# A change to a kernel

A Trainium2 kernel in raw Bass. Each change is traced through the code before it is run; then its result is given, and at the end why.

## The inputs

The reference program's inputs, by name, type and shape:

~~~text
x: float32 [625, 1024]
src: int32 [20000]
dst: int32 [20000]
edge_type_2: int32 [20000]
edge_type_8: int32 [20000]
L0_gnn_ln_weight: float32 [1024]
L0_gnn_W_rel: float32 [2, 1024, 286]
L0_gnn_W_root: float32 [1024, 286]
L0_gnn_conv_bias: float32 [286]
L0_gnn_wo_weight: float32 [286, 1024]
L1_gnn_weight: float32 [8, 1024, 1024]
L1_gnn_root: float32 [1024, 1024]
L1_gnn_bias: float32 [1024]
L1_gnn_w_gate: float32 [2048, 1024]
L1_gnn_b_gate: float32 [1024]
~~~

## The kernel

This version passes the check below. Parts that the changes do not touch are left out, as marked.

~~~python
from contextlib import ExitStack
import concourse.bass as bass
from concourse import mybir
ALU = mybir.AluOpType
ACT = mybir.ActivationFunctionType
AX = mybir.AxisListType
F32 = mybir.dt.float32
F16 = mybir.dt.float16
I32 = mybir.dt.int32
RMAX = bass.bass_isa.ReduceOp.max
P = 128
NODES, D = 625, 1024
NT = -(-NODES // P)
NPAD = NT * P
TAIL = NODES - (NT - 1) * P
DC = D // P
HALF = D // 2
# ... lines 18 to 20 left out
R0, R1 = 2, 8
# ... lines 22 to 28 left out
WCOLS = WIN * (R0 + R1)
# ... lines 30 to 40 left out
X_GAIN = 2.0 ** 9
PROD_GAIN = 2.0 ** -17
EPS_RMS, EPS_LN = 1e-6, 1e-5
U_W0, U_WO, U_ROOT, U_REL = 0, 1, 2, 4
F3 = (1 + R0) * F
FH = F3 // 2
U_GX = U_REL + 2 * R1
U_GU = U_GX + 2
UNITS = U_GU + 2
def build(nc, x_d, src_d, dst_d, t2_d, t8_d, lnw_d, wrel_d, wroot_d, cb_d, wo_d,
          w1_d, root_d, b1_d, wg_d, bg_d, out_d):
    with ExitStack() as ctx:
        def sb(name, shape, dt):
            return ctx.enter_context(nc.sbuf_tensor(name, shape, dt))
        def ps(name, shape, dt):
            return ctx.enter_context(nc.psum_tensor(name, shape, dt))
        def sem(name):
            return ctx.enter_context(nc.semaphore(name))
        x = sb("x", [P, NT, D], F32)
        u_mem = sb("u_mem", [P, NT * D], F32)
        xT = sb("xT", [P, 2, DC, NPAD], F16)
        stage = sb("stage", [P, 2, DC * HALF], F32)
        wsplit = sb("wsplit", [P, 2, 2, DC * HALF], F16)
        p_mem = sb("p_mem", [P, 2 * NT * HALF], F32)
        c_mem = sb("c_mem", [P, R1 * NT * NPAD], F16)
        vec = sb("vec", [P, D], F32)
        convb = sb("convb", [P, F], F32)
        ident = sb("ident", [P, P], F32)
        iota_src = sb("iota_src", [P, NPAD], F16)
        iota_win = sb("iota_win", [P, WCOLS], F16)
        win_base = sb("win_base", [P, NWIN], F32)
        keyT = sb("keyT", [EC, CH, 3], F32)
        ones = sb("ones", [P, 1], F16)
        eps = sb("eps", [P, 3], F32)
# ... lines 75 to 81 stand in the diff
        am = sb("am", [P, 2], F32)
        ar = sb("ar", [P, 2], F32)
        lnmax = sb("lnmax", [P, 1], F32)
        rowmax = sb("rowmax", [P, 2, NT], F32)
        ss = sb("ss", [P, NT], F32)
        std = sb("std", [P, 3, NT], F32)
        rstd = sb("rstd", [P, 3, NT], F32)
        stats = sb("stats", [P, 2, NT, 2, 6], F32)
        mv = sb("mv", [P, 2, NT, 2], F32)
        coef0 = sb("coef0", [P, R0, NT], F32)
        coef = sb("coef", [P, NT], F32)
        cy = sb("cy", [P, NT], F32)
        cz = sb("cz", [P, 2, NT], F32)
        ci = sb("ci", [P, 4], F32)
        shift = sb("shift", [P, NT], F32)
        u = u_mem[:, :].rearrange("p (t d) -> p t d", t=NT)
        w_cnt = R0 * NT * NPAD // 2
        cnt2 = u_mem[:, 0:w_cnt].bitcast(F16).rearrange("p (r s n) -> p r s n", r=R0, s=NT)
        acc0 = u_mem[:, w_cnt:w_cnt + NT * FPAD].rearrange("p (t f) -> p t f", t=NT)
        cnt8 = c_mem[:, :].rearrange("p (r s n) -> p r s n", r=R1, s=NT)
        us = c_mem[:, 0:2 * NT * D].bitcast(F32).rearrange("p (t d) -> p t d", t=NT)
        uT = c_mem[:, 2 * NT * D:4 * NT * D].rearrange("p (a c n) -> p a c n", a=2, c=DC)
        gate_land = c_mem[:, 4 * NT * D:4 * NT * D + DC * HALF]
# ... lines 105 to 112 left out
        w_q = NT * R0 * F // 2
        q_part = [st_mem[:, a * w_q:(a + 1) * w_q].bitcast(F16).rearrange("p (s f) -> p s f", s=NT) for a in range(2)]
        root_stage = xT[:, :, :, :].rearrange("p a c n -> p (a c n)")[:, 0:2 * DC * HALF].bitcast(F32)
        wo_at = 2 * DC * HALF - FC * D
# ... lines 117 to 121 left out
        w_p = NT * HALF
        p_part = [[p_mem[:, s * w_p + a * w_p // 2:s * w_p + (a + 1) * w_p // 2].bitcast(F16).rearrange(
            "p (t f) -> p t f", t=NT) for a in range(2)] for s in range(2)]
        zx = [p_mem[:, s * w_p:(s + 1) * w_p].rearrange("p (t f) -> p t f", t=NT) for s in range(2)]
# ... lines 126 to 131 left out
        sc_f, rows_f, lnsc_f = sc[:, :, :].bitcast(F32), rows[:, :, :, :].bitcast(F32), lnsc[:, :].bitcast(F32)
        psP = ps("psP", [P, NT, 512], F32)
        psA = ps("psA", [P, 2, 512], F32)
        psC = ps("psC", [P, 512], F32)
# ... lines 136 to 151 left out
        keyT_ready = sem("keyT_ready")
        bounds_ready = sem("bounds_ready")
        bounds_max = sem("bounds_max")
        table_ready = sem("table_ready")
        onehot_free = sem("onehot_free")
        onehot_ready = sem("onehot_ready")
        chunk_ready = sem("chunk_ready")
        win_counted = sem("win_counted")
        counts_padded = sem("counts_padded")
# ... lines 161 to 167 stand in the diff
        turned = sem("turned")
        turned_hi = sem("turned_hi")
        turned_split = sem("turned_split")
        wsum_ready = sem("wsum_ready")
        max_ready = sem("max_ready")
        scale_step = sem("scale_step")
        whi_ready = sem("whi_ready")
        wlo_ready = sem("wlo_ready")
        w_used = sem("w_used")
# ... lines 177 to 197 left out
        p_full = sem("p_full")
        p_hi = sem("p_hi")
        p_done = sem("p_done")
        coef_ready = sem("coef_ready")
# ... lines 202 to 204 left out
        us_ready = sem("us_ready")
        tanh_ready = sem("tanh_ready")
        z_full = sem("z_full")
        z_done = sem("z_done")
        out_ready = sem("out_ready")
        out_stored = sem("out_stored")
        block = ctx.enter_context(nc.Block())
        def unit_weights(i, slot):
            st, hi, lo = flat_weights(i, slot)
            c = FC if i == U_WO else DC
            return [v.rearrange("p (c f) -> p c f", c=c) for v in (st, hi, lo)]
        def flat_weights(i, slot):
            n = DC * F3 if i == U_W0 else FC * D if i == U_WO else DC * HALF
            if i == U_W0:
                return st_mem[:, 0:n], sp_mem[:, 0:n], sp_mem[:, n:2 * n]
            st = st_mem[:, wo_at:wo_at + n] if i == U_WO else root_stage if i == U_ROOT else stage[:, slot, :]
            return st, wsplit[:, slot, 0, 0:n], wsplit[:, slot, 1, 0:n]
        def scale_col(i, slot):
            return i if i <= U_WO else 2 + slot
        def blocks_of(t):
            k = AHEAD
            for n in BLOCKS:
                yield [(t * sum(BLOCKS) + (k + m), (k + m) % 2) for m in range(n)]
                k += n
        def by_twos(engine, j0, j1, window):
            if j1 - j0 > 3:
                with engine.Fori(0, (j1 - j0) // 2) as it:
                    for b in range(2):
                        window(2 * it + (j0 + b), (j0 + b) % 2)
# ... lines 234 to 239 stand in the diff
        @block.sync
        def _(sp):
            for a, v in enumerate((src_d, dst_d, t8_d, t2_d)):
                sp.dma_start(edges[:, a, :, :], v.rearrange("(h p e) -> p h e", p=CP, e=EC)).then_inc(edges_loaded, 16)
            sp.dma_start(x[:, 0:NT - 1, :], x_d[0:(NT - 1) * P, :].rearrange("(t p) d -> p t d", p=P)).then_inc(x_loaded, 16)
            sp.wait_ge(x_padded, 1)
            sp.dma_start(x[0:TAIL, NT - 1, :], x_d[(NT - 1) * P:NODES, :]).then_inc(x_loaded, 16)
            sp.dma_start(vec[:, :], lnw_d.partition_broadcast(P)).then_inc(lnw_loaded, 16)
            def by_chunk(v):
# ... lines 249 to 255 left out
            def load(i, slot, src):
                sp.wait_ge(wlo_ready, i - 1)
                sp.dma_start(unit_weights(REL, slot)[0], src).then_inc(stage_full[slot], 16)
            sp.wait_ge(wlo_ready, 1)
            sp.wait_ge(wo_padded, 1)
            st_wo = unit_weights(U_WO, 1)[0]
            sp.dma_start(st_wo[:, 0:FC - 1, :], by_chunk(wo_d[0:(FC - 1) * P, :])).then_inc(stage_full[1], 16)
            sp.dma_start(st_wo[0:F - (FC - 1) * P, FC - 1, :], wo_d[(FC - 1) * P:F, :]).then_inc(wo_tail_loaded, 16)
            sp.wait_ge(w_used, 1)
            sp.dma_start(unit_weights(U_ROOT, 0)[0], by_chunk(root_d[:, 0:HALF])).then_inc(stage_full[0], 16)
            load(U_ROOT + 1, 1, by_chunk(root_d[:, HALF:D]))
            sp.wait_ge(agg0_full, NT * R0)
            w1_v = w1_d.rearrange("r (c p) f -> p (r c) f", p=P)
            with sp.Fori(0, R1) as r:
                for h in range(2):
                    load(U_REL + 2 * r + h, h, w1_v[:, bass.ts(r, DC), h * HALF:(h + 1) * HALF])
            sp.wait_ge(p_done, 2 * NT)
            sp.dma_start(vec[:, :], bg_d.partition_broadcast(P)).then_inc(gate_bias_loaded, 16)
            for k, top in ((U_GX, D), (U_GU, 0)):
                for h in range(2):
                    load(k + h, h, by_chunk(wg_d[top:top + D, h * HALF:(h + 1) * HALF]))
            for t in range(NT):
                n = P if t < NT - 1 else TAIL
                sp.wait_ge(out_ready, t + 1)
# ... lines 280 to 282 left out
        def _(pool):
# ... lines 284 to 295 left out
            nc.gpsimd.iota(iota_win[:, 0:WIN * R1].rearrange("p (w r) -> p w r", r=R1), pattern=[[16, WIN], [1, R1]],
                           base=0, **loose).then_inc(consts_ready, 1)
            nc.gpsimd.iota(iota_win[:, WIN * R1:WCOLS].rearrange("p (w r) -> p w r", r=R0), pattern=[[16, WIN], [1, R0]],
# ... lines 299 to 304 left out
            nc.gpsimd.memset(cnt8[:, :, :, NPAD - WPAD:NPAD], 0.0).then_inc(counts_padded, 1)
# ... lines 306 to 309 left out
            def unit_max(i, slot):
                pool.wait_ge(wsum_ready, i + 1)
                pool.sem_inc(pool_turns, 1)
# ... lines 313 to 315 left out
            nc.gpsimd.memset(unit_weights(U_WO, 1)[0][:, FC - 1, :], 0.0).then_inc(wo_padded, 1)
            unit_max(U_WO, 1)
# ... lines 318 to 321 left out
        def _(act):
# ... lines 323 to 325 left out
            act.wait_ge(sumsq_ready, NT)
            act.wait_ge(consts_ready, 12)
            nc.scalar.activation(std[:, 0, :], ss[:, :], ACT.Sqrt, bias=eps[:, 0:1], scale=1.0 / D).then_inc(rms_std_ready, 1)
            def split_hi(k, t, dst, gain):
                if k == 1:
                    act.wait_ge(wlo_ready, U_ROOT + 1)
                for g in range(2):
                    n = 2 * NT * k + 2 * t + g
                    act.wait_ge(turned, n + 1)
# ... lines 335 to 359 stand in the diff
            def copy_window(j, b):
                for bank, s0, s1 in ((2 * b, 0, 3), (2 * b + 1, 3, NT)):
                    w = psP[:, bank, 0:(s1 - s0) * WCOLS].rearrange("p (s k) -> p s k", k=WCOLS)
                    w8 = w[:, :, 0:WIN * R1].rearrange("p s (w r) -> p s r w", r=R1)
                    w2 = w[:, :, WIN * R1:WCOLS].rearrange("p s (w r) -> p s r w", r=R0)
                    o8 = cnt8[:, :, s0:s1, bass.ts(j, WIN)].rearrange("p r s w -> p s r w")
                    o2 = cnt2[:, :, s0:s1, bass.ts(j, WIN)].rearrange("p r s w -> p s r w")
                    nc.scalar.activation(o8, w8, ACT.Copy)
                    last = nc.scalar.activation(o2, w2, ACT.Copy)
# ... lines 369 to 381 left out
            def q_high(t, h):
                act.wait_ge(q_full, 2 * t + h + 1)
                src, cols = ((psA[:, 0, F:FH], slice(0, FH - F)), (psA[:, 1, 0:FH], slice(FH - F, F3 - F)))[h]
                nc.scalar.activation(q_part[0][:, t, cols], src, ACT.Copy, scale=PROD_GAIN).then_inc(q_hi, 1)
            split_hi(0, 0, xT, 1.0)
            copy_windows(0, 1)
            split_hi(0, 1, xT, 1.0)
            split_hi(0, 2, xT, 1.0)
            copy_windows(1, 2)
            split_hi(0, 3, xT, 1.0)
            split_hi(0, 4, xT, 1.0)
            weight_sum(U_W0, 0, 48)
            copy_windows(2, 4)
            weight_hi(U_W0, 0)
# ... lines 396 to 405 left out
            def copy_tiles(copy):
# ... lines 407 to 409 left out
                weight_sum(U_WO, 1, slot_load(U_WO))
# ... lines 411 to 415 left out
            weight_hi(U_WO, 1)
            def elu_exponential(t):
                act.wait_ge(agg0_done, R0 * t + R0)
# ... lines 419 to 427 left out
            weight_sum(U_ROOT, 0, slot_load(U_ROOT))
# ... lines 429 to 431 left out
            weight_hi(U_ROOT, 0)
            y_high(4)
            def ln_deviation(k, t):
                act.wait_ge(ln_var[k], t + 1)
                nc.scalar.activation(std[:, 1 + k, t:t + 1], mv[:, k, t, 1:2], ACT.Sqrt, bias=eps[:, 1:2]).then_inc(ln_std[k], 1)
            def x1_apply(t):
                act.wait_ge(ln_factors, 2 * t + 2)
                nc.scalar.activation(x[:, t, :], x[:, t, :], ACT.Identity, bias=shift[:, t:t + 1],
                                     scale=rstd[:, 1, t:t + 1]).then_inc(x1_ready, 1)
            for t in range(NT):
                ln_deviation(0, t)
# ... lines 443 to 448 stand in the diff
                for t in tiles:
                    act.wait_ge(p_full, NT * (i - U_ROOT) + t + 1)
# ... lines 451 to 458 stand in the diff
                weight_sum(i + 1, 1 - slot, loads, REL)
                p_high(i, slot, range(0, 2), first)
                weight_hi(i + 1, 1 - slot, shape_of=REL)
                p_high(i, slot, range(2, NT), first)
            rel_step(U_REL, 0, slot_load(U_REL + 1), first=True)
            rel_step(U_REL + 1, 1, slot_load(U_REL + 2), first=True)
            rel_step(U_REL + 2, 0, slot_load(U_REL + 3))
            with act.Fori(0, R1 - 2) as k:
                for s in range(2):
                    rel_step(U_REL + 3 + 2 * k + s, 1 - s, slot_load(U_REL + 4 + s) + 16 * k)
            rel_step(U_GX - 1, 1, slot_load(U_GX))
            weight_sum(U_GX + 1, 1, slot_load(U_GX + 1))
            weight_hi(U_GX + 1, 1)
            weight_sum(U_GU, 0, slot_load(U_GU))
# ... lines 473 to 486 stand in the diff
                ln_deviation(1, t)
        @block.tensor
        def _(pe):
            pe.wait_ge(consts_ready, 1)
            pe.wait_ge(keys_ready, 5)
            for a in range(3):
                for h in range(2):
                    last = nc.tensor.transpose(psC[0:EC, (2 * a + h) * CP:(2 * a + h + 1) * CP], ekey[:, a, h, :], ident[0:CP, 0:CP])
            last.then_inc(keys_turned, 1)
            def turn(k, t, src, ready):
                pe.wait_ge(ready, t + 1)
                for g in range(2):
                    n = 2 * NT * k + 2 * t + g
                    if n >= 2:
                        pe.wait_ge(turned_split, n - 1)
                    for c in range(4):
                        last = nc.tensor.transpose(psA[:, g, c * P:(c + 1) * P],
                                                   src[:, t, (4 * g + c) * P:(4 * g + c + 1) * P], ident[:, :])
                    last.then_inc(turned, 1)
            pe.wait_ge(table_ready, 1)
            most_chunks = pe.value_load(most[0:1, 0:1], min_val=1, max_val=CH)
            def count_chunk(b, src, win, first):
                for s in range(NT):
                    col = (s % 3) * WCOLS
                    last = nc.tensor.matmul(psP[:, 2 * b + s // 3, col:col + WCOLS], src[:, s * P:(s + 1) * P], win,
                                            start=(first and s % 3 == 0), stop=False, skip_group_check=True)
                return last
            def count_pair(b, slot, first):
                count_chunk(b, ring_src[:, slot, 0, :], ring_win[:, slot, 0, :], first)
# ... lines 516 to 536 left out
            def product(out, lhs, i, slot, t, cols, part=None):
                _, hi, lo = unit_weights(i, slot)
                chunks = FC if i == U_WO else DC
                for c in part or range(chunks):
                    for a, w, first in ((0, hi, c == 0), (0, lo, False), (1, hi, False)):
                        last = nc.tensor.matmul(out, lhs[:, a, c, bass.ts(t, P)], w[:, c, cols],
                                                start=first, stop=(c == chunks - 1 and a == 1))
                return last
            def weights_ready(i):
                pe.wait_ge(whi_ready, i + 1)
                pe.wait_ge(wlo_ready, i + 1)
            def count_tile(t, count):
                for n, windows in enumerate(blocks_of(t)):
# ... lines 550 to 554 left out
                    if n == 0:
                        weights_ready(U_W0)
                        pe.wait_ge(turned_split, 2 * NT)
                    last = product(psA[:, h, 0:FH], xT, U_W0, 0, t, slice(h * FH, (h + 1) * FH),
# ... lines 559 to 561 left out
            turn(0, 0, xs, xs_ready)
            count_windows(0, 1)
            turn(0, 1, xs, xs_ready)
            turn(0, 2, xs, xs_ready)
            count_windows(1, 2)
            turn(0, 3, xs, xs_ready)
            turn(0, 4, xs, xs_ready)
            count_windows(2, AHEAD)
            with pe.If(most_chunks <= MEET):
                with pe.Fori(0, NT) as t:
                    count_tile(t, count_few)
            with pe.Else():
                with pe.Fori(0, NT) as t:
                    count_tile(t, count_any)
            degrees = psC[:, 0:(R1 + R0) * NT].rearrange("p (r t) -> p r t", t=NT)
            def degree(r, counts):
                for t in range(NT):
                    for s in range(NT):
# ... lines 580 to 585 stand in the diff
            for r in range(R0):
                last = degree(R1 + r, cnt2[:, r, :, :])
            last.then_inc(deg0_full, 1)
            pe.wait_ge(q_full, 2 * NT)
            pe.sem_inc(w_used, 1)
            pe.wait_ge(q_done, 3 * NT + 3)
            def aggregate0(t):
                for r in range(R0):
                    n = R0 * t + r
                    if n >= 3:
                        pe.wait_ge(agg0_done, n - 2)
                    for s in range(NT):
                        for a in range(2):
                            last = nc.tensor.matmul(psP[:, 2 + n % 3, 0:F], cnt2[:, r, s, t * P:(t + 1) * P],
# ... lines 600 to 609 left out
            def wo_product(t):
                if t == 0:
                    weights_ready(U_WO)
                else:
                    pe.wait_ge(agg0_done, NT * R0)
                pe.wait_ge(y_hi, t + 1)
                pe.wait_ge(y_lo, t + 1)
                for n in range(2 * t, 2 * t + 2):
                    if n >= NT:
                        pe.wait_ge(wo_added, n - NT + 1)
                    product(psP[:, n % NT, :], yT, U_WO, 1, t, slice(n % 2 * HALF, (n % 2 + 1) * HALF)).then_inc(wo_full, 1)
            def tile_product(i, slot, t, first=False):
# ... lines 622 to 630 stand in the diff
                pe.wait_ge(wo_added, NT + t + 1)
                pe.wait_ge(turned_split, 2 * NT + 2 * t + 2)
                tile_product(U_ROOT, 0, t, first=True)
            for t in range(NT - 1):
                aggregate0(t)
# ... lines 636 to 641 stand in the diff
            wo_product(1)
            turn_y(4)
            wo_product(2)
            pe.wait_ge(y_lo, NT)
            turn(1, 0, x, x1_ready)
            wo_product(3)
            wo_product(4)
# ... lines 649 to 665 stand in the diff
                    if not (first and t < 2):
                        pe.wait_ge(agg_done, NT * j + t - 1)
                    for s in range(NT):
                        for a in range(2):
# ... lines 670 to 714 stand in the diff
            def step(ins):
                steps[0] += 1
                ins.then_inc(dve_steps, 1)
                dve.wait_ge(dve_steps, steps[0])
            ts, stt, tt = nc.vector.tensor_scalar, nc.vector.scalar_tensor_tensor, nc.vector.tensor_tensor
            def exponents(dst, bits, least=EXP_LEAST):
                return (lambda: ts(dst[0], bits, EXP_MASK, None, ALU.bitwise_and),
                        lambda: ts(dst[1], dst[0], float(least * EXP_ONE), None, ALU.max),
                        lambda: ts(dst[2], dst[1], -1.0, float((254 + TOP) * EXP_ONE), ALU.mult, ALU.add),
                        lambda: ts(dst[3], dst[1], float(TOP * EXP_ONE), None, ALU.subtract))
# ... lines 725 to 735 left out
            stt(ekey[:, 1, :, :], edges[:, 1, :, :], 16.0, edges[:, 2, :, :], ALU.mult, ALU.add).then_inc(keys_ready, 1)
            stt(ekey[:, 2, :, :], edges[:, 1, :, :], 16.0, edges[:, 3, :, :], ALU.mult, ALU.add).then_inc(keys_ready, 1)
# ... lines 738 to 740 left out
            step(ts(ctmp[:, 4, :], ctmp[:, 2, :], 16.0, 16.0 * (WIN - 1), ALU.mult, ALU.subtract))
            step(ts(ctmp[:, 5, :], ctmp[:, 3, :], 16.0, None, ALU.mult))
            dve.wait_ge(consts_ready, 12)
            base = win_base[0:CP, :]
            for h in range(2):
                step(ts(wtmp[:, h, :], base, ctmp[:, 5, h:h + 1], None, ALU.is_le))
                step(stt(wtmp[:, 2 + h, :], base, ctmp[:, 4, h:h + 1], wtmp[:, h, :], ALU.is_ge, ALU.mult))
                step(ts(wtmp[:, 4 + h, :], wtmp[:, 2 + h, :], ctmp[:, 0, h:h + 1], None, ALU.mult))
                step(ts(wtmp[:, 6 + h, :], wtmp[:, 2 + h, :], ctmp[:, 1, h:h + 1], None, ALU.mult))
# ... lines 750 to 752 left out
            nc.vector.tensor_copy(keyT[:, :, :].rearrange("p k a -> p a k"),
                                  psC[0:EC, 0:3 * CH].rearrange("p (a k) -> p a k", a=3)).then_inc(keyT_ready, 1)
# ... lines 755 to 757 left out
            step(ts(row(12), row(10), -1.0, 200.0, ALU.mult, ALU.add))
            step(tt(row(13), row(11), row(12), ALU.subtract))
            pairs_i = wtmp[0:1, 14, :].bitcast(I32)
            step(ts(pairs_i, row(13), 0.5, 0.25, ALU.mult, ALU.add))
            step(ts(row(15), pairs_i, float(PAIRS), None, ALU.max))
            step(ts(row(16), row(15), -2.0, float(CH), ALU.mult, ALU.add))
            step(nc.vector.tensor_tensor_scan(row(17), row(22), row(15), 0.0, ALU.mult, ALU.add))
# ... lines 765 to 768 left out
            step(ts(table[:, :, 4], row(12), float(CH - MEET), None, ALU.min))
# ... lines 770 to 773 left out
            step(ts(vec[:, :], vec[:, :], lnsc_f[:, 2:3], LN_GAIN, ALU.mult, ALU.mult))
            def split_lo(k, t, dst, gain):
                for g in range(2):
                    n = 2 * NT * k + 2 * t + g
                    dve.wait_ge(turned_hi, n + 1)
                    hi = dst[:, 0, 4 * g:4 * g + 4, t * P:(t + 1) * P]
                    lo = dst[:, 1, 4 * g:4 * g + 4, t * P:(t + 1) * P]
                    stt(lo, psA[:, g, :].rearrange("p (c n) -> p c n", c=4), gain, hi,
                        ALU.mult, ALU.subtract).then_inc(turned_split, 1)
            def unit_scale(i, slot, shape_of=None):
                j = shape_of if shape_of is not None else i
                c = scale_col(j, slot)
                dve.wait_ge(max_ready, i + 1)
                for k, f in enumerate(exponents([sc[:, c, a:a + 1] for a in range(4)], ar[:, slot:slot + 1].bitcast(I32))):
                    if k in (1, 2):
                        dve.wait_ge(scale_step, 4 * i + k)
                    f().then_inc(scale_step, 1)
            def unit_lo(i, slot, shape_of=None):
                j = shape_of if shape_of is not None else i
                st, hi, lo = flat_weights(j, slot)
                dve.wait_ge(whi_ready, i + 1)
                stt(lo, st, sc_f[:, scale_col(j, slot), 2:3], hi, ALU.mult, ALU.subtract).then_inc(wlo_ready, 1)
            dve.sem_inc(onehot_free, RING)
            dve.sem_inc(win_counted, 2)
            dve.sem_inc(win_free, 2)
            dve.sem_inc(q_done, 3)
# ... lines 800 to 802 left out
            win8 = iota_win[0:EC, 0:WIN * R1]
            win2 = iota_win[0:EC, WIN * R1:WCOLS]
            def onehot_few(j, b):
                chunk = dve.value_load(table[0:1, j, 4:5], min_val=0, max_val=CH - MEET)
                wb = win_base[0:EC, bass.ts(j, 1)]
                dve.wait_ge(win_counted, j + 1)
                for a, w, cols in ((1, win8, slice(0, WIN * R1)), (2, win2, slice(WIN * R1, WCOLS))):
                    n = w.shape[1]
                    stt(oh_win[:, b, :, cols], w.unsqueeze(1).broadcast_to([EC, MEET, n]), wb,
                        keyT[:, bass.ds(chunk, MEET), a:a + 1].broadcast_to([EC, MEET, n]), ALU.add, ALU.is_equal)
                for k in range(MEET):
                    ts(oh_src[:, b, k, :], iota_src[0:EC, :], keyT[:, chunk + k, 0:1], None,
                       ALU.is_equal).then_inc(chunk_ready, 1)
            def onehot_any(j, b):
# ... lines 817 to 819 left out
                with dve.Fori(0, pairs) as p:
# ... lines 821 to 823 left out
                    wb = win_base[0:EC, bass.ts(j, 1)]
                    for e in range(2):
                        k = (chunk + 2 * p).with_bounds(min_val=0, max_val=CH - 2) + e
                        ts(ring_src[:, slot, e, :], iota_src[0:EC, :], keyT[:, k, 0:1], None, ALU.is_equal)
                        ts(ring_win[:, slot, e, 0:WIN * R1], win8, wb, keyT[:, k, 1:2], ALU.add, ALU.is_equal)
                        last = ts(ring_win[:, slot, e, WIN * R1:WCOLS], win2, wb, keyT[:, k, 2:3],
                                  ALU.add, ALU.is_equal)
# ... lines 831 to 836 left out
            def first_sums(t, h):
                dve.wait_ge(q_hi, 2 * t + (h + 1))
                if h == 0:
                    stt(acc0[:, t, 0:F], psA[:, 0, 0:F], ci[:, 0:1], convb[:, :], ALU.mult, ALU.add).then_inc(q_done, 1)
                src, cols = ((psA[:, 0, F:FH], slice(0, FH - F)), (psA[:, 1, 0:FH], slice(FH - F, F3 - F)))[h]
                stt(q_part[1][:, t, cols], src, PROD_GAIN, q_part[0][:, t, cols], ALU.mult, ALU.subtract).then_inc(q_done, 1)
            onehot_windows(0, 1)
            dve.wait_ge(rms_std_ready, 1)
            step(nc.vector.reciprocal(rstd[:, 0, :], std[:, 0, :]))
            for t in range(NT):
                stt(xs[:, t, :], x[:, t, :], rstd[:, 0, t:t + 1], vec[:, :], ALU.mult, ALU.mult).then_inc(xs_ready, 1)
            split_lo(0, 0, xT, 1.0)
            split_lo(0, 1, xT, 1.0)
            onehot_windows(1, 2)
            split_lo(0, 2, xT, 1.0)
            split_lo(0, 3, xT, 1.0)
            onehot_windows(2, 3)
            split_lo(0, 4, xT, 1.0)
            onehot_windows(3, 5)
            unit_scale(U_W0, 0)
            onehot_windows(5, FIRST)
            unit_lo(U_W0, 0)
            dve.wait_ge(wlo_ready, 1)
            nc.vector.memset(acc0[:, :, F:FPAD], 0.0).then_inc(acc_padded, 1)
            step(tt(ci[:, 0:1], sc_f[:, U_W0, 3:4], lnsc_f[:, 3:4], ALU.mult))
            step(ts(ci[:, 1:2], ci[:, 0:1], 1.0 / (LN_GAIN * PROD_GAIN), None, ALU.mult))
            step(ts(ci[:, 0:1], ci[:, 0:1], 1.0 / LN_GAIN, None, ALU.mult))
            dve.wait_ge(convb_loaded, 16)
            step(ts(convb[:, :], convb[:, :], 1.0, None, ALU.add))
            def onehot_tile(t, onehots, first=False):
                for n, windows in enumerate(blocks_of(t)):
                    if not (first and n == 0):
                        for j, b in windows:
                            onehots(j, b)
                    if n == 0 and not first:
# ... lines 872 to 874 left out
            def onehot_tiles(onehots):
                onehot_tile(0, onehots, first=True)
# ... lines 877 to 883 left out
            unit_scale(U_WO, 1)
            dve.wait_ge(deg0_full, 1)
            rc0 = rcnt0[:, :, :].rearrange("p r t -> p (r t)")
            step(ts(rc0, psC[:, R1 * NT:(R1 + R0) * NT], 1.0, None, ALU.max))
            step(nc.vector.reciprocal(rc0, rc0))
            step(ts(coef0[:, :, :].rearrange("p r t -> p (r t)"), rc0, ci[:, 1:2], None, ALU.mult))
            dve.wait_ge(acc_padded, 1)
            dve.wait_ge(q_done, 3 * NT + 3)
            def agg0_add(t):
                for r in range(R0):
                    n = R0 * t + r
# ... lines 895 to 897 left out
                    stt(acc0[:, t, 0:F], psP[:, 2 + n % 3, 0:F], coef0[:, r, t:t + 1], acc0[:, t, 0:F],
                        ALU.mult, ALU.add).then_inc(agg0_done, 1)
            def elu_end(t0, t1):
                for t in range(t0, t1):
                    dve.wait_ge(elu_exp, t + 1)
                    stt(acc0[:, t, 0:F], elu_tmp[:, t, :], 1.0, acc0[:, t, 0:F], ALU.min, ALU.max).then_inc(elu_done, 1)
# ... lines 904 to 906 left out
                for t in range(t0, t1):
                    ts(acc0[:, t, 0:F], acc0[:, t, 0:F], -1.0, rows_f[:, 0, 2, t:t + 1], ALU.add, ALU.mult).then_inc(y_ready, 1)
                ts(cy[:, t0:t1], rows_f[:, 0, 3, t0:t1], sc_f[:, U_WO, 3:4], None, ALU.mult).then_inc(cy_ready, 1)
# ... lines 910 to 918 left out
            unit_lo(U_WO, 1)
# ... lines 920 to 923 left out
            unit_scale(U_ROOT, 0)
# ... lines 925 to 927 left out
            def norm_stats(k, t, h):
                step(nc.vector.bn_stats(stats[:, k, t, h, :], x[:, t, h * HALF:(h + 1) * HALF]))
            def norm_var(k, t):
                nc.vector.bn_aggr(mv[:, k, t, :], stats[:, k, t, :, :].rearrange("p h s -> p (h s)")).then_inc(ln_var[k], 1)
            def norm_reciprocal(k, t):
                dve.wait_ge(ln_std[k], t + 1)
                dve.wait_ge(ln_var[k], t + 1)
                return nc.vector.reciprocal(rstd[:, 1 + k, t:t + 1], std[:, 1 + k, t:t + 1])
            def norm_apply(k, t, ready):
                step(norm_reciprocal(k, t))
                ts(x[:, t, :], x[:, t, :], mv[:, k, t, 0:1], rstd[:, 1 + k, t:t + 1], ALU.subtract, ALU.mult).then_inc(ready, 1)
            dve.wait_ge(x_doubled, NT)
            for t in range(NT):
                for h in range(2):
                    n = 2 * t + h
                    dve.wait_ge(wo_full, n + 1)
                    xv = x[:, t, h * HALF:(h + 1) * HALF]
                    dve.wait_ge(cy_ready, t // 2 + 1)
                    stt(xv, psP[:, n % NT, :], cy[:, t:t + 1], xv, ALU.mult, ALU.add).then_inc(wo_added, 1)
                    dve.wait_ge(wo_added, n + 1)
                    norm_stats(0, t, h)
                norm_var(0, t)
                norm_reciprocal(0, t).then_inc(ln_factors, 1)
                dve.wait_ge(ln_factors, 2 * t + 1)
# ... lines 952 to 961 stand in the diff
                if kind == "rel":
                    dve.wait_ge(p_hi, NT * (i - U_REL) + t + 1)
                    ins = stt(p_part[slot][1][:, t, :], src, PROD_GAIN, p_part[slot][0][:, t, :], ALU.mult, ALU.subtract)
                else:
                    dve.wait_ge(p_full, k)
# ... lines 967 to 985 stand in the diff
                for t in range(NT):
                    uv = u[:, t, h * HALF:(h + 1) * HALF]
                    dve.wait_ge(agg_full, NT * j + t + 1)
                    stt(uv, psA[:, (NT * h + t) % 2, :], coef[:, t:t + 1], uv, ALU.mult, ALU.add).then_inc(agg_done, 1)
            def plain_factor(i, slot):
                if i != U_ROOT:
                    dve.wait_ge(p_done, NT * (i - U_ROOT))
# ... lines 993 to 1009 stand in the diff
                evacuate(i, slot, 2, "rel")
                unit_lo(i + 1, 1 - slot, REL)
                evacuate(i, slot, 3, "rel")
                evacuate(i, slot, 4, "rel")
                if agg:
                    agg_add(agg[0], 1 - slot)
# ... lines 1016 to 1030 stand in the diff
            evacuate(U_GX, 0, 1, "gate", 0)
            evacuate(U_GX, 0, 2, "gate", 0)
            unit_lo(U_GX + 1, 1)
            evacuate(U_GX, 0, 3, "gate", 0)
            evacuate(U_GX, 0, 4, "gate", 0)
            unit_scale(U_GU, 0)
            agg_add(2 * R1 - 1, 1)
            plain_factor(U_GX + 1, 1)
            dve.wait_ge(agg_done, 2 * R1 * NT)
# ... lines 1040 to 1071 stand in the diff
        "L1_gnn_b_gate"]
def kernel(**inputs):
    import numpy as np
    import concourse.bacc as bacc
    from concourse.bass_utils import run_bass_kernel_spmd
    nc = bacc.Bacc("TRN2", target_bir_lowering=False, num_devices=1)
    arrays, args = {}, []
    for name in _INS:
        a = np.ascontiguousarray(inputs[name])
# ... lines 1081 to 1086 left out
~~~

## The check

Each version is built for the chip and then run in the instruction-level simulator with its race detector on. The run must end, and the outputs must be finite and agree with the reference within bounds. A version can fail by a data race, a semaphore race, a deadlock, NaN or inf, wrong values, a read of memory that it has not written, or a refusal by the build. The simulator fills memory that was never written with NaN and refuses most reads of bytes that still belong to an earlier tile.

## Change 1, to the kernel above

~~~diff
--- before.py
+++ after.py
@@ -75,7 +75,7 @@
         table = sb("table", [1, NWIN, 5], I32)
         most = sb("most", [1, 1], I32)
         rcnt0 = sb("rcnt0", [P, R0, NT], F32)
-        rcnt = sb("rcnt", [P, NT], F32)
+        rcnt = sb("rcnt", [P, R1, NT], F32)
         sc = sb("sc", [P, 4, 4], I32)
         rows = sb("rows", [P, 2, 4, NT], I32)
         lnsc = sb("lnsc", [P, 4], I32)
@@ -161,7 +161,6 @@
         win_free = sem("win_free")
         deg0_full = sem("deg0_full")
         deg_full = sem("deg_full")
-        rcnt_step = sem("rcnt_step")
         sumsq_ready = sem("sumsq_ready")
         rms_std_ready = sem("rms_std_ready")
         xs_ready = sem("xs_ready")
@@ -234,6 +233,10 @@
                 j0 = j1 - (j1 - j0) % 2
             for j in range(j0, j1):
                 window(j, j % 2)
+        GATE = [(0, 0), (1, 0), (0, 1), (1, 1)] + [(t, h) for t in range(2, NT) for h in range(2)]
+        def gate_turn(n):
+            t, h = GATE[n]
+            return 2 * t + h
         REL = U_REL
         def slot_load(i):
             return 16 * (i // 2) + 48 if i % 2 == 0 else 16 * (i // 2 + 1)
@@ -335,25 +338,28 @@
                     nc.scalar.activation(dst[:, 0, 4 * g:4 * g + 4, t * P:(t + 1) * P],
                                          psA[:, g, :].rearrange("p (c n) -> p c n", c=4),
                                          ACT.Copy, scale=gain).then_inc(turned_hi, 1)
+            def slot_used(i, j):
+                if j <= U_ROOT + 1 and j != REL:
+                    act.wait_ge(w_used, 2 if j == U_ROOT + 1 else 1)
+                else:
+                    act.wait_ge(p_full, NT * (i - (U_ROOT + 1)))
             def weight_sum(i, slot, loads, shape_of=None):
                 j = shape_of if shape_of is not None else i
                 st, land, _ = flat_weights(j, slot)
                 act.wait_ge(stage_full[slot], loads)
                 if j == U_WO:
                     land = wo_land
-                elif j == U_ROOT:
-                    act.wait_ge(w_used, 1)
                 elif j == U_GU + 1:
                     land = gate_land
                 elif j != U_W0:
-                    act.wait_ge(w_used, i - 1)
+                    slot_used(i, j)
                 nc.scalar.activation(land, st, ACT.Abs, accum_out=am[:, slot:slot + 1]).then_inc(wsum_ready, 1)
             def weight_hi(i, slot, shape_of=None):
                 j = shape_of if shape_of is not None else i
                 st, hi, _ = flat_weights(j, slot)
                 act.wait_ge(scale_step, 4 * i + 4)
                 if j in (U_WO, U_GU + 1):
-                    act.wait_ge(w_used, i if j == U_WO else i - 1)
+                    slot_used(i, j)
                 nc.scalar.activation(hi, st, ACT.Copy, scale=sc_f[:, scale_col(j, slot), 2:3]).then_inc(whi_ready, 1)
             act.wait_ge(table_ready, 1)
             most_chunks = act.value_load(most[0:1, 0:1], min_val=1, max_val=CH)
@@ -443,6 +449,10 @@
                 x1_apply(t)
                 if t >= 1:
                     split_hi(1, t - 1, xT, X_GAIN)
+                if t == 2:
+                    weight_sum(U_ROOT + 1, 1, slot_load(U_ROOT + 1))
+                if t == 3:
+                    weight_hi(U_ROOT + 1, 1)
             split_hi(1, NT - 1, xT, X_GAIN)
             def p_high(i, slot, tiles, first=False):
                 j = i - U_REL
@@ -451,8 +461,6 @@
                     if t == 0 and not first:
                         act.wait_ge(agg_full, NT * (j - 1))
                     nc.scalar.activation(p_part[slot][0][:, t, :], psP[:, t, :], ACT.Copy, scale=PROD_GAIN).then_inc(p_hi, 1)
-            weight_sum(U_ROOT + 1, 1, slot_load(U_ROOT + 1))
-            weight_hi(U_ROOT + 1, 1)
             weight_sum(U_REL, 0, slot_load(U_REL), REL)
             weight_hi(U_REL, 0)
             def rel_step(i, slot, loads, first=False):
@@ -473,14 +481,18 @@
             act.wait_ge(row_scaled, 1)
             for t in range(NT):
                 nc.scalar.activation(us[:, t, :], u[:, t, :], ACT.Copy, scale=rows_f[:, 1, 2, t:t + 1]).then_inc(us_ready, 1)
+            split_hi(2, 0, uT, 1.0)
             weight_hi(U_GU, 0)
             weight_sum(U_GU + 1, 1, slot_load(U_GU + 1))
-            for t in range(NT):
+            split_hi(2, 1, uT, 1.0)
+            def u_tanh(t):
                 act.wait_ge(us_ready, t + 1)
                 nc.scalar.activation(u[:, t, :], u[:, t, :], ACT.Tanh).then_inc(tanh_ready, 1)
-            split_hi(2, 0, uT, 1.0)
+            for t in range(3):
+                u_tanh(t)
             weight_hi(U_GU + 1, 1)
-            split_hi(2, 1, uT, 1.0)
+            for t in range(3, NT):
+                u_tanh(t)
             for t in range(NT):
                 if t + 2 < NT:
                     split_hi(2, t + 2, uT, 1.0)
@@ -580,6 +592,9 @@
                         last = nc.tensor.matmul(degrees[:, r, t:t + 1], counts[:, s, t * P:(t + 1) * P], ones[:, :],
                                                 start=(s == 0), stop=(s == NT - 1))
                 return last
+            def degrees8(r0, r1):
+                for r in range(r0, r1):
+                    degree(r, cnt8[:, r, :, :]).then_inc(deg_full, 1)
             pe.wait_ge(win_free, NWIN + 2)
             pe.wait_ge(keyT_ready, 1)
             pe.wait_ge(counts_padded, 2)
@@ -622,9 +637,6 @@
                 if not first:
                     pe.wait_ge(p_done, NT * (i - U_ROOT - 1) + t + 1)
                 product(psP[:, t, :], xT, REL, slot, t, slice(0, HALF)).then_inc(p_full, 1)
-            def unit_used(i):
-                pe.wait_ge(p_full, NT * (i - U_ROOT + 1))
-                pe.sem_inc(w_used, 1)
             def root_product(t):
                 if t == 0:
                     weights_ready(U_ROOT)
@@ -636,6 +648,7 @@
             turn_y(0)
             turn_y(1)
             aggregate0(NT - 1)
+            degrees8(0, 3)
             wo_product(0)
             turn_y(2)
             turn_y(3)
@@ -649,17 +662,16 @@
             pe.wait_ge(wo_full, 2 * NT)
             pe.sem_inc(w_used, 1)
             turn(1, 1, x, x1_ready)
+            degrees8(3, R1)
             for t in range(2, NT):
                 root_product(t - 2)
                 turn(1, t, x, x1_ready)
             root_product(NT - 2)
             root_product(NT - 1)
-            unit_used(U_ROOT)
             def products(i, slot):
                 weights_ready(i)
                 for t in range(NT):
                     tile_product(i, slot, t)
-                unit_used(i)
             def aggregate(j, r, h, first=False):
                 pe.wait_ge(p_done, NT * (j + U_REL - U_ROOT + 1))
                 for t in range(NT):
@@ -670,45 +682,46 @@
                             last = nc.tensor.matmul(psA[:, (NT * h + t) % 2, :], cnt8[:, r, s, t * P:(t + 1) * P],
                                                     p_part[h][a][:, s, :], start=(s == 0 and a == 0), stop=(s == NT - 1 and a == 1))
                     last.then_inc(agg_full, 1)
-            def degree8(r):
-                degree(r, cnt8[:, r, :, :]).then_inc(deg_full, 1)
             products(U_ROOT + 1, 1)
             pe.wait_ge(turned_split, 4 * NT)
             products(U_REL, 0)
-            degree8(0)
             products(U_REL + 1, 1)
             aggregate(0, 0, 0, first=True)
             products(U_REL + 2, 0)
             aggregate(1, 0, 1)
             with pe.Fori(0, R1 - 2) as k:
-                degree8(k + 1)
                 products(U_REL + 3 + 2 * k, 1)
                 aggregate(2 + 2 * k, k + 1, 0)
                 products(U_REL + 4 + 2 * k, 0)
                 aggregate(3 + 2 * k, k + 1, 1)
-            degree8(R1 - 1)
             products(U_GX - 1, 1)
             aggregate(2 * R1 - 2, R1 - 1, 0)
             products(U_GX, 0)
             aggregate(2 * R1 - 1, R1 - 1, 1)
-            products(U_GX + 1, 1)
-            pe.wait_ge(p_done, NT * (U_GU - U_ROOT))
             pe.wait_ge(agg_done, NT * 2 * R1)
-            def gate_product(t):
+            for t in range(NT):
+                tile_product(U_GX + 1, 1, t)
+                if t in (1, 3):
+                    turn(2, t // 2, us, us_ready)
+            def gate_product(n):
+                t, h = GATE[n]
                 pe.wait_ge(turned_hi, 4 * NT + 2 * t + 2)
                 pe.wait_ge(turned_split, 4 * NT + 2 * t + 2)
-                for h in range(2):
-                    n = 2 * t + h
-                    if t == 0:
-                        weights_ready(U_GU + h)
-                    if n >= NT:
-                        pe.wait_ge(z_done, n - NT + 1)
-                    product(psP[:, n % NT, :], uT, REL, h, t, slice(0, HALF)).then_inc(z_full, 1)
-            turn(2, 0, us, us_ready)
-            for t in range(NT):
+                if t == 0:
+                    weights_ready(U_GU + h)
+                if n >= NT:
+                    pe.wait_ge(z_done, 1 + gate_turn(n - NT))
+                product(psP[:, n % NT, :], uT, REL, h, t, slice(0, HALF)).then_inc(z_full, 1)
+            pe.wait_ge(p_done, NT * (U_GU - U_ROOT))
+            gate_product(0)
+            turn(2, 2, us, us_ready)
+            for n in range(1, 4):
+                gate_product(n)
+            for t in range(2, NT):
                 if t + 1 < NT:
                     turn(2, t + 1, us, us_ready)
-                gate_product(t)
+                gate_product(2 * t)
+                gate_product(2 * t + 1)
         @block.vector
         def _(dve):
             steps = [0]
@@ -952,10 +965,15 @@
                 ts(shift[:, t:t + 1], mv[:, 0, t, 0:1], rstd[:, 1, t:t + 1], -1.0, ALU.mult, ALU.mult).then_inc(ln_factors, 1)
                 if t == 0:
                     y_low(4)
+                if t == 2:
                     unit_lo(U_ROOT, 0)
-                else:
+                    split_lo(1, 0, xT, X_GAIN)
+                if t >= 2:
                     split_lo(1, t - 1, xT, X_GAIN)
+                if t == 3:
+                    unit_scale(U_ROOT + 1, 1)
             split_lo(1, NT - 1, xT, X_GAIN)
+            unit_lo(U_ROOT + 1, 1)
             def evacuate(i, slot, t, kind, h=0):
                 k = NT * (i - U_ROOT) + t + 1
                 src = psP[:, t, :]
@@ -967,19 +985,10 @@
                     dst = u[:, t, h * HALF:(h + 1) * HALF] if kind == "root" else zx[h][:, t, :]
                     ins = stt(dst, src, ci[:, 3:4], vec[:, h * HALF:(h + 1) * HALF], ALU.mult, ALU.add)
                 ins.then_inc(p_done, 1)
-            def reciprocals(r, first):
-                if not first:
-                    dve.wait_ge(coef_ready, 2 * r)
-                dve.wait_ge(deg_full, r + 1)
-                ts(rcnt[:, :], degrees[:, r, :], 1.0, None, ALU.max).then_inc(rcnt_step, 1)
-                dve.wait_ge(rcnt_step, 2 * r + 1)
-                nc.vector.reciprocal(rcnt[:, :], rcnt[:, :]).then_inc(rcnt_step, 1)
-                dve.wait_ge(rcnt_step, 2 * r + 2)
-            degrees = psC[:, 0:(R1 + R0) * NT].rearrange("p (r t) -> p r t", t=NT)
-            def agg_coef(j, slot, first=False):
-                if not first:
+            def agg_coef(j, r, slot):
+                if not (isinstance(j, int) and j == 0):
                     dve.wait_ge(agg_done, NT * j)
-                ts(coef[:, :], rcnt[:, :], sc_f[:, scale_col(REL, slot), 3:4], 1.0 / (X_GAIN * PROD_GAIN),
+                ts(coef[:, :], rcnt[:, r, :], sc_f[:, scale_col(REL, slot), 3:4], 1.0 / (X_GAIN * PROD_GAIN),
                    ALU.mult, ALU.mult).then_inc(coef_ready, 1)
             def agg_add(j, h):
                 dve.wait_ge(coef_ready, j + 1)
@@ -993,17 +1002,15 @@
                 step(ts(ci[:, 3:4], sc_f[:, scale_col(REL, slot), 3:4], 1.0 / X_GAIN, None, ALU.mult))
             def root_step(i, slot):
                 plain_factor(i, slot)
-                evacuate(i, slot, 0, "root", slot)
-                unit_scale(i + 1, 1 - slot, REL)
-                evacuate(i, slot, 1, "root", slot)
-                unit_lo(i + 1, 1 - slot, REL)
-                for t in range(2, NT):
+                for t in range(NT):
                     evacuate(i, slot, t, "root", slot)
+                    if slot and t == 0:
+                        unit_scale(i + 1, 1 - slot, REL)
+                    if slot and t == 1:
+                        unit_lo(i + 1, 1 - slot, REL)
             def rel_step(i, slot, agg=None):
                 if agg:
-                    if slot:
-                        reciprocals(agg[1], agg[2])
-                    agg_coef(agg[0], 1 - slot, agg[2])
+                    agg_coef(agg[0], agg[1], 1 - slot)
                 evacuate(i, slot, 0, "rel")
                 unit_scale(i + 1, 1 - slot, REL)
                 evacuate(i, slot, 1, "rel")
@@ -1016,15 +1023,19 @@
             dve.wait_ge(bias_loaded, 16)
             root_step(U_ROOT, 0)
             root_step(U_ROOT + 1, 1)
+            dve.wait_ge(deg_full, R1)
+            rc = rcnt[:, :, :].rearrange("p r t -> p (r t)")
+            step(ts(rc, psC[:, 0:R1 * NT], 1.0, None, ALU.max))
+            step(nc.vector.reciprocal(rc, rc))
             rel_step(U_REL, 0)
-            rel_step(U_REL + 1, 1, (0, 0, True))
-            rel_step(U_REL + 2, 0, (1, 0, False))
+            rel_step(U_REL + 1, 1, (0, 0))
+            rel_step(U_REL + 2, 0, (1, 0))
             with dve.Fori(0, R1 - 2) as k:
-                rel_step(U_REL + 3 + 2 * k, 1, (2 + 2 * k, k + 1, False))
-                rel_step(U_REL + 4 + 2 * k, 0, (3 + 2 * k, k + 1, False))
-            rel_step(U_GX - 1, 1, (2 * R1 - 2, R1 - 1, False))
+                rel_step(U_REL + 3 + 2 * k, 1, (2 + 2 * k, k + 1))
+                rel_step(U_REL + 4 + 2 * k, 0, (3 + 2 * k, k + 1))
+            rel_step(U_GX - 1, 1, (2 * R1 - 2, R1 - 1))
             dve.wait_ge(gate_bias_loaded, 16)
-            agg_coef(2 * R1 - 1, 1)
+            agg_coef(2 * R1 - 1, R1 - 1, 1)
             plain_factor(U_GX, 0)
             evacuate(U_GX, 0, 0, "gate", 0)
             unit_scale(U_GX + 1, 1)
@@ -1040,32 +1051,34 @@
             for t in range(NT):
                 step(nc.vector.tensor_reduce(rowmax[:, 1, t:t + 1], u[:, t, :], AX.X, ALU.max, apply_absolute_value=True))
             row_scales([rows[:, 1, a, :] for a in range(4)], rowmax[:, 1, :].bitcast(I32), row_scaled)
+            split_lo(2, 0, uT, 1.0)
             unit_lo(U_GU, 0)
             step(ts(cz[:, 0, :], rows_f[:, 1, 3, :], sc_f[:, scale_col(REL, 0), 3:4], None, ALU.mult))
             for t in range(NT):
                 evacuate(U_GX + 1, 1, t, "gate", 1)
+            split_lo(2, 1, uT, 1.0)
             unit_scale(U_GU + 1, 1)
-            split_lo(2, 0, uT, 1.0)
             unit_lo(U_GU + 1, 1)
             dve.wait_ge(scale_step, 4 * UNITS)
             step(ts(cz[:, 1, :], rows_f[:, 1, 3, :], sc_f[:, scale_col(REL, 1), 3:4], None, ALU.mult))
             for t in range(NT):
-                if t + 1 < NT:
-                    split_lo(2, t + 1, uT, 1.0)
+                if t + 2 < NT:
+                    split_lo(2, t + 2, uT, 1.0)
                 dve.wait_ge(tanh_ready, t + 1)
                 step(tt(u[:, t, :], u[:, t, :], x[:, t, :], ALU.subtract))
                 for h in range(2):
                     n = 2 * t + h
                     cols = slice(h * HALF, (h + 1) * HALF)
-                    dve.wait_ge(z_full, n + 1)
-                    stt(zx[h][:, t, :], psP[:, n % NT, :], cz[:, h, t:t + 1], zx[h][:, t, :], ALU.mult, ALU.add).then_inc(z_done, 1)
+                    at = GATE.index((t, h))
+                    dve.wait_ge(z_full, at + 1)
+                    stt(zx[h][:, t, :], psP[:, at % NT, :], cz[:, h, t:t + 1], zx[h][:, t, :], ALU.mult, ALU.add).then_inc(z_done, 1)
                     dve.wait_ge(z_done, n + 1)
                     step(tt(zx[h][:, t, :], zx[h][:, t, :], u[:, t, cols], ALU.mult))
                     step(stt(x[:, t, cols], x[:, t, cols], 2.0, zx[h][:, t, :], ALU.mult, ALU.add))
                     norm_stats(1, t, h)
+                    if t and h == 0:
+                        norm_apply(1, t - 1, out_ready)
                 norm_var(1, t)
-                if t:
-                    norm_apply(1, t - 1, out_ready)
             norm_apply(1, NT - 1, out_ready)
 _INS = ["x", "src", "dst", "edge_type_2", "edge_type_8", "L0_gnn_ln_weight", "L0_gnn_W_rel", "L0_gnn_W_root",
         "L0_gnn_conv_bias", "L0_gnn_wo_weight", "L1_gnn_weight", "L1_gnn_root", "L1_gnn_bias", "L1_gnn_w_gate",
~~~

### Trace

1. Hunks in order.
- `rcnt` becomes [P, R1, NT], 160 B per partition instead of 20 B. `rcnt_step` goes.
- `GATE` and `gate_turn` are new: a list of ten (t, h) pairs and its index into `z_done`.
- `slot_used` replaces the `w_used` waits in `weight_sum` and `weight_hi`, using `p_full` from the relation units on.
- ACT: the sum and high part of unit U_ROOT+1 move into the layer-norm loop at t == 2 and t == 3.
- ACT tail: `split_hi(2, 0..1)` moves ahead of the tanh work, and tanh is split 3 + 2.
- PE: `degrees8` computes the eight degrees early, in two calls writing `degrees` in psC. `unit_used` and `degree8` go. Gate turns and products are reordered by `GATE`.
- DVE: in the norm loop `unit_lo(U_ROOT, 0)` moves from t == 0 to t == 2, with `split_lo(1, 0)` and `split_lo(1, 1)` behind it. `unit_scale` and `unit_lo` of U_ROOT+1 move there or just after.
- DVE: `reciprocals` becomes one pair of steps after `deg_full` reaches R1. `agg_coef` indexes `rcnt[:, r, :]`. The gate tail reads `psP` through `GATE.index`.

2. Growth of `rcnt` is 140 B per partition, which is small. NODES = 625 gives NT = 5 and NPAD = 640. U_ROOT = 2, U_REL = 4, U_GX = 20, U_GU = 22.

3. `slot_used`. Unit i reuses the slot of unit i-2, whose products end at `p_full` = NT*(i-2-U_ROOT+1) = NT*(i-3). The new wait is `NT * (i - (U_ROOT + 1))`, the same number. For i = 4 it is 5, the end of U_ROOT. For `weight_hi(U_GU + 1)` it is 5*20 = 100, the end of U_GX+1. For j = U_WO it is `w_used` 1, and for j = U_ROOT+1 it is `w_used` 2, which PE raises after `wo_full` 10. Inside the loop j is REL = 4, so no comparison is made on a register value. These waits cover the removed ones.

4. Norm loop, trip 0. DVE waits `wo_full` 1 and 2, runs the statistics, raises `ln_var[0]`, and waits `dve.wait_ge(ln_std[k], t + 1)` with value 1. ACT issues `ln_deviation(0, 0)`, which supplies it. DVE raises `ln_factors` to 2 and runs `y_low(4)`. In the new version it does not run `unit_lo(U_ROOT, 0)` here. ACT runs `x1_apply(0)` and no split.

5. Trip 1. ACT issues `ln_deviation(0, 1)`, then `x1_apply(1)` after `ln_factors` 4. DVE supplies that in its own trip 1, needing `ln_std[0]` = 2, already given. DVE has neither a split nor a low part in this trip, because both new conditions start at t = 2.

6. ACT then takes the unchanged `if t >= 1: split_hi(1, t - 1, xT, X_GAIN)` with t = 1. Its first line is `if k == 1: act.wait_ge(wlo_ready, U_ROOT + 1)`, a wait for 3. The wait is real in purpose: `root_stage` is a view of `xT`, which `unit_lo(U_ROOT, 0)` still has to read. Is `wlo_ready` already 3? The increments come from `unit_lo`: U_W0 gives 1, U_WO gives 2, and U_ROOT gives 3. `weights_ready(i)` waits for i + 1, so the count is one per unit. The third increment is now in DVE trip 2.

7. Can DVE reach that line in trip 2? Before it stand `norm_var(0, 2)` and `norm_reciprocal(0, 2).then_inc(ln_factors, 1)`. The latter begins with `dve.wait_ge(ln_std[0], 3)`. The third increment of `ln_std[0]` comes from `ln_deviation(0, 2)` on ACT. The loop places that at the start of ACT trip 2, behind `split_hi(1, 0)` of trip 1.

8. Could ACT pass the blocked wait? The printed kernel shows `x1_apply(t)` directly after `ln_deviation(0, t)`, with no hidden line. The Trainium skill's TensorE page gives ACT and DVE as strict FIFO, so neither engine steps over its wait. The ring is closed: ACT waits for `wlo_ready` 3 from DVE trip 2, while DVE waits for `ln_std[0]` 3 from ACT trip 2.

9. Does PE or SP break the ring? PE increments neither semaphore; the printed increments of `wlo_ready` are in `unit_lo` and those of `ln_std` in `ln_deviation`. SP only waits on `wlo_ready`. In the earlier text `unit_lo(U_ROOT, 0)` sat in the t == 0 branch, ahead of ACT trip 1, so the same ACT order was satisfiable there. Moving it two trips later crosses the unchanged split at t = 1.

10. Something earlier? `degrees8(0, 3)` follows `aggregate0(NT - 1)`, whose waits on `agg0_done` lie after the DVE reads of psC for `rc0` in DVE order, where those reads ran under `step`. Its `cnt8` operands are behind `win_free` and `counts_padded`, awaited before the degree-0 matmuls. Whether the left-out `turn_y` touches psC is not visible. No printed line shows a conflict.

11. Gate order, briefly. `GATE` runs (0,0), (1,0), (0,1), (1,1), then t = 2 to 4. At n = 5 the PE wait is `1 + gate_turn(0)` = 1; at n = 6, the pair (1,0) has turn 2, so 3; at n = 7, turn 1, so 2. DVE increments `z_done` in (t, h) order and reads `at % NT`, so each bank is evacuated before reuse.

12. `reciprocals`. `rcnt` is written by two stepped instructions after `deg_full` 8, before the first `agg_coef`. `isinstance(j, int) and j == 0` skips only the first `agg_done` wait. This closes.

13. Weighing: the ring of steps 6 to 8 depends on no timing and arises before the relation loop. Every schedule should stop with ACT in `split_hi(1, 0)` and DVE in `norm_reciprocal(0, 2)`. The forecast is a deadlock.

Verdict before the run: it deadlocks (chance of passing: 3 in 100).

### Result

The version deadlocked.

~~~text
DeadlockException: Deadlock detected!
simulate(): machine quiescent with 40 timeline(s) still parked — deadlock:
  core 0 I-1167: parked on SemWait { wait: SyncWait { sync_type: semaphore, id: 139, ant_name: Some("wlo_ready"), wait_mode: sem_ge_imm, wait_value: Some(3), wait_reg: None }, receive_overhead_ns: 4 }
  core 0 I-12710: parked on SemWait { wait: SyncWait { sync_type: semaphore, id: 160, ant_name: Some("ln_std0"), wait_mode: sem_ge_imm, wait_value: Some(3), wait_reg: None }, receive_overhead_ns: 11 }
  core 0 I-13339: parked on SemWait { wait: SyncWait { sync_type: semaphore, id: 139, ant_name: Some("wlo_ready"), wait_mode: sem_ge_reg, wait_value: None, wait_reg: Some("SP_tmp_82") }, receive_overhead_ns: 0 }
  core 0 I-169: parked on SemWait { wait: SyncWait { sync_type: semaphore, id: 135, ant_name: Some("wsum_ready"), wait_mode: sem_ge_reg, wait_value: None, wait_reg: Some("Pool_tmp_166") }, receive_overhead_ns: 8 }
  core 0 I-5561: parked on SemWait { wait: SyncWait { sync_type: semaphore, id: 134, ant_name: Some("turned_split"), wait_mode: sem_ge_imm, wait_value: Some(11), wait_reg: None }, receive_overhead_ns: 29 }
[cut]
~~~

## Trying a fix

Steps 6 to 8 found it: the park on `wlo_ready` 3 is ACT in `split_hi(1, 0)`; the park on `ln_std0` 3 is DVE in `norm_reciprocal(0, 2)`. The printed list is cut. Moving ACT's first split to trip 2 keeps the later `unit_lo(U_ROOT, 0)`.

~~~diff
--- before.py
+++ after.py
@@ -448,5 +448,7 @@
                 ln_deviation(0, t)
                 x1_apply(t)
-                if t >= 1:
+                if t == 2:
+                    split_hi(1, 0, xT, X_GAIN)
+                if t >= 2:
                     split_hi(1, t - 1, xT, X_GAIN)
                 if t == 2:
~~~

ACT now issues `ln_deviation(0, 2)` and `x1_apply(2)` before its first wait for `wlo_ready` 3, so DVE trip 2 reaches `unit_lo(U_ROOT, 0)`. PE's `turn(1, 1)` needs `turned_split` 12, which `split_lo(1, 0)` then gives; `w_used` 2 needs only `wo_added` 5, raised earlier in DVE trip 2. Split order and counts stay. The remaining risk is a hidden fault in psC use or in the gate tail; the printed waits there close. Chance of passing: 85 in 100.

The patched version passed the check.

The run confirms that the patched order ends with right values and no race; it was not run on a chip. The patch cures the fault: `act.wait_ge(wlo_ready, U_ROOT + 1)` stays, and the whole change is kept. It gives up ACT's split of tile 0 in trip 1. In the forecast, "needs only `wo_added` 5" is false: `wo_product(4)` also waits for `y_hi` and `y_lo` at 5, and the earlier `turn(1, 0, x, x1_ready)` for `x1_ready` 1. The lines that raise `y_hi` and `y_lo` are left out; that these counts arrive in the patched order rests on the run.

## Why change 1 failed

Before an engine that takes its instructions in order waits for a signal, it must have issued every signal of its own that is still needed, directly or through another engine, for its partner to reach the instruction that raises it. The rule comes from the code plus the strict FIFO queues that the Trainium skill's TensorE page states for ScalarE and VectorE. The earlier kernel was protected because DVE issued `unit_lo(U_ROOT, 0)` in trip 0. A chip should hang too, as the waits are unsatisfiable (not run).

The trace in hindsight. The forecast was right, by the right cause. Steps 6 to 8 decided it, and they hold. Recounted: 160 - 20 = 140 B, `p_full` 5 for unit 4 and 100 for U_GU+1, and `z_done` waits of 1, 3 and 2. Step 10 left open whether `turn_y`, which is left out, touches psC; the failing run does not settle it, but the patched version keeps the early `degrees8` and passed. The trace passes over one removal: the new loop for U_GX+1 no longer calls `weights_ready`. The wait for `agg_done` 80 before it covers that, since DVE issues `unit_lo(U_GX + 1, 1)` ahead of the last `agg_add`.

To carry over. When a semaphore increment moves later on one engine, list each wait for that count on the other engines, and check that none of them blocks its engine before that engine has given a signal that the first engine still needs, directly or through a third engine, to reach the increment.
